# A change to a kernel

A Trainium2 kernel in Tile. Each change is traced through the code before it is run; then its result is given, and at the end why.

## The inputs

The reference program's inputs, by name, type and shape:

~~~text
x: float32 [4, 512, 128, 64]
L0_conv_ln_attn_g: float32 [8192]
L0_conv_ln_attn_b: float32 [8192]
L0_conv_ln_freq_g: float32 [8192]
L0_conv_ln_freq_b: float32 [8192]
L0_conv_ln_time_g: float32 [8192]
L0_conv_ln_time_b: float32 [8192]
L0_conv_Wk: float32 [8192, 64]
L0_conv_Wv: float32 [8192, 64]
L0_conv_Wr: float32 [8192, 64]
L0_conv_Wo: float32 [64, 8192]
L0_conv_w_decay: float32 [64]
L0_conv_freq_W: float32 [64, 64, 3]
L0_conv_freq_b: float32 [64]
L0_conv_time_W: float32 [8192, 1, 3]
L0_conv_time_b: float32 [8192]
L0_conv_time_ln_g: float32 [8192]
L0_conv_time_ln_b: float32 [8192]
L0_conv_ffn_W1: float32 [64, 256]
L0_conv_ffn_b1: float32 [256]
L0_conv_ffn_W2: float32 [256, 64]
L0_conv_ffn_b2: float32 [64]
L1_conv_w_real: float32 [64, 128, 128]
L1_conv_w_imag: float32 [64, 128, 128]
~~~

## The kernel

This version passes the check below. Parts that the changes do not touch are left out, as marked.

~~~python
from contextlib import ExitStack, nullcontext
import numpy as np
import concourse.bass as bass
import concourse.tile as tile
from concourse import mybir
from concourse.masks import make_identity
from concourse._compat import with_exitstack
F32 = mybir.dt.float32
AF = mybir.ActivationFunctionType
ALU = mybir.AluOpType
PSUM = bass.MemoryType.PSUM
DRAM = bass.MemoryType.DRAM
P = 128
T = 512
NF = 128
H = 64
D = NF * H
NCH = D // P
SL = 512
NS = D // SL
NPR = NCH // 2
NT = T // P
S = 64
FF = 4 * H
M = 128
KMA = 25
HALO = KMA // 2
TURN = 16
MODES = np.concatenate([np.arange(0, M, 4), np.arange(2, M, 4), np.arange(1, M, 2)])
HALVES = np.arange(D).reshape(-1, 2, 2, 2, H)
HALVES[:, 1] = HALVES[:, 1, :, ::-1].copy()
HALVES = HALVES.reshape(D)
EPS = 1e-5
# ... lines 34 to 60 left out
):
    B = x.shape[0]
    dram = ctx.enter_context(tc.tile_pool(name="dram", bufs=1, space=DRAM))
    x4 = [dram.tile([T, D], F32, tag=f"x4_{b}", name=f"x4_{b}") for b in range(B)]
    after = layer0(tc, dram, x, xt, vecs, wkvr, wo, wdec, wconv, fbias, w1, fb1, w2, fb2, x4)
    layer1(tc, x4, wri, dftv, dftu, dftd, dfte, idfte, idfto, avg, avgh, out, after)
@with_exitstack
def layer0(ctx, tc, dram, x, xt, vecs, wkvr, wo, wdec, wconv, fbias, w1, fb1, w2, fb2, x4):
    nc = tc.nc
    B = x.shape[0]
    x2d = [dram.tile([NCH, P, T], F32, tag=f"x2_{b}", name=f"x2_{b}") for b in range(B)]
    tod = [dram.tile([NCH, P, T], F32, tag=f"to_{b}", name=f"to_{b}") for b in range(B)]
    cgd = dram.tile([NCH, 2, P], F32, tag="cgd", name="cgd")
    decay = ctx.enter_context(tc.tile_pool(name="decay", bufs=1))
    fr = ctx.enter_context(tc.tile_pool(name="fr", bufs=3))
    wxp = ctx.enter_context(tc.tile_pool(name="wxp", bufs=2))
    const = ctx.enter_context(tc.tile_pool(name="const", bufs=1))
    bk = ctx.enter_context(tc.tile_pool(name="bk", bufs=2))
    rowp = ctx.enter_context(tc.tile_pool(name="rowp", bufs=1))
    tiny = ctx.enter_context(tc.tile_pool(name="tiny", bufs=2))
    ps_a = ctx.enter_context(tc.tile_pool(name="ps_a", bufs=1, space=PSUM))
    ps_c = ctx.enter_context(tc.tile_pool(name="ps_c", bufs=1, space=PSUM))
    ps_s = ctx.enter_context(tc.tile_pool(name="ps_s", bufs=1, space=PSUM))
    ps_m = ctx.enter_context(tc.tile_pool(name="ps_m", bufs=1, space=PSUM))
    ps_p = ctx.enter_context(tc.tile_pool(name="ps_p", bufs=1, space=PSUM))
    def two(pool, tag):
        return pool.tile([P, 2, SL], F32, tag=tag, name=tag)
    ident = const.tile([P, P], F32, name="ident")
    make_identity(nc, ident)
    mhalf = const.tile([P, NT], F32, name="mhalf")
    nc.gpsimd.memset(mhalf, -0.5)
    ones = const.tile([P, 32], F32, name="ones")
    nc.gpsimd.memset(ones, 1.0)
    pick = const.tile([P, 2], F32, name="pick")
# ... lines 95 to 97 left out
    onesd = const.tile([P, 1], F32, name="onesd")
    nc.gpsimd.memset(onesd, 1.0 / D)
    def load(name, src):
        t = const.tile(list(src.shape), F32, name=name)
        nc.scalar.dma_start(t, src)
        return t
# ... lines 104 to 111 left out
    sel = fr.tile([P, 2, 2, S], F32, name="sel", bufs=1)
    for k in range(2):
        for i in range(2):
            nc.vector.tensor_copy(sel[:, k, i, :], ident[:, k * S : (k + 1) * S])
    nc.scalar.activation(dec, dec, AF.Exp)
    nc.scalar.activation(dec, dec, AF.Exp, scale=-1.0)
    decb = decay.tile([P, T + 2 * P], F32, name="decb")[:, 0:T]
    nc.vector.tensor_copy(decb, dec.to_broadcast([P, T]))
    cgs = [fr.tile([P, P], F32, name=f"cg{k}", bufs=1) for k in range(3)]
    for cg in cgs:
        nc.gpsimd.memset(cg, 0.0)
    at_one = const.tile([P, 2], F32, name="at_one")
    nc.vector.tensor_reduce(at_one[:, 0:1], ident.rearrange("p (q k) -> p q k", k=32)[:, :, 1], mybir.AxisListType.X, ALU.add)
    nc.vector.tensor_scalar(at_one[:, 1:2], at_one[:, 0:1], -1.0, 1.0, ALU.mult, ALU.add)
    cbias = const.tile([P, NCH], F32, name="cbias")
    tb_all = vec[:, TB, :]
    fix = vec[:, G3 : B3 + 1, :].rearrange("p k c -> p c k")
    AHEAD = 14
    halves = [slice(0, H), slice(H, P)]
    def neighbours(q, c):
        return (c - 1, q), (c + 1, 1 - q)
    def rows_of(q, d):
        return 1 - q if d < 0 else q
    def prepare():
        both = rowp.tile([P, SL], F32, tag="rg", name="both")[:, 0:P].rearrange("p (k c) -> p k c", k=2)
        pcs = two(ps_c, "c"), two(ps_m, "m")
        for k, v in ((0, G2), (1, B2)):
            for r in range(2):
                for q in range(2):
# ... lines 141 to 143 left out
                    nc.tensor.matmul(
                        o[:, at], lhsT=wc_sb[:, q, 0:P], rhs=src[:, at], start=q == 0, stop=True,
                        skip_group_check=True,
                    )
                for q in range(2):
                    j = r if q == 0 else 1 - r
                    for d, n in neighbours(q, 0):
                        first, last = 2 * q + j, 2 * q + j + NCH - 4
                        first, last = first + 4 * (first + d < 0), last - 4 * (last + d >= NCH)
                        qn = (first + d) // 2 % 2
                        rs = halves[rows_of(qn, d)]
                        nc.tensor.matmul(
                            pcs[r][halves[n], k, first : last + 1 : 4], lhsT=wc_sb[rs, qn, P:],
                            rhs=vec[rs, v, first + d : last + d + 1 : 4], start=False, stop=True,
                            skip_group_check=True,
                        )
        for r in range(2):
# ... lines 161 to 165 left out
        pg = two(ps_c, "c")
        nc.tensor.transpose(pg[:, 0, 0:P], both.rearrange("p k c -> p (k c)"), ident)
        cgt = rowp.tile([P, SL], F32, tag="state", name="cgt")[:, 0:P]
        nc.vector.tensor_copy(cgt, pg[:, 0, 0:P])
        for k in range(2):
            nc.scalar.dma_start(cgd[:, k, :], cgt[k * NCH : (k + 1) * NCH, :])
        t012 = rowp.tile([P, SL], F32, tag="rg", name="t012")[:, 0 : 3 * NCH].rearrange("p (k c) -> p k c", k=3)
# ... lines 173 to 183 left out
    sums = {}
    def rsqrt(rs, var):
        nc.gpsimd.tensor_scalar(rs, var, EPS, None, ALU.add)
        nc.gpsimd.tensor_tensor(rs, rs, mhalf, ALU.pow)
    def cols(name):
        return tiny.tile([P, NT], F32, tag=name, name=name)
    def spread(ps, col):
        for t in range(NT):
            nc.tensor.matmul(
                ps[:, t * P : (t + 1) * P], lhsT=col[:, t : t + 1].to_broadcast([P, P]), rhs=ident,
                start=True, stop=True,
            )
    def add_up(st, i, pair, squares, first, last):
        for j in range(2):
            for k, src in ((0, pair), (1, squares)):
                q = 2 * j + k
                nc.tensor.matmul(
                    st[32 * q : 32 * q + 32, :], lhsT=ones, rhs=src[:, j, :],
                    start=first, stop=last,
                )
    def finish(st, bank, tag):
        s_sb = rowp.tile([P, SL], F32, tag="s", name="s_sb")
        nc.scalar.copy(s_sb, st)
        yield CHAIN
        pm = bank()
# ... lines 209 to 213 left out
        me = tiny.tile([P, NT, 2], F32, tag=f"me{tag}", name="me")
        nc.vector.tensor_copy(me.rearrange("p t k -> p (t k)"), pm[:, 0 : 2 * NT])
        return me[:, :, 0], me[:, :, 1]
    def moments(mean, square, tag):
        var, rs, mrs = cols(f"var{tag}"), cols(f"rs{tag}"), cols(f"mrs{tag}")
        nc.vector.tensor_tensor(var, mean, mean, ALU.mult)
        nc.vector.tensor_tensor(var, square, var, ALU.subtract)
        rsqrt(rs, var)
        nc.vector.tensor_tensor(mrs, mean, rs, ALU.mult)
        return rs, mrs
    def rows(bank, a, b, names):
        both = rowp.tile([P, 2, SL], F32, tag=names, name=names)
        for k, col in enumerate((a, b)):
            pb = bank()
            spread(pb, col)
            nc.scalar.copy(both[:, k, :], pb)
            yield CHAIN
        return both[:, 0, :], both[:, 1, :]
    def pair_of(row):
        return row.unsqueeze(1).to_broadcast([P, 2, SL])
    def load_x(b, i):
        xp = fr.tile([P, 2, SL], F32, tag="xp", name="xp")
        nc.sync.dma_start(xp, xt[b, 2 * i : 2 * i + 2].rearrange("c p t -> p c t"))
        return xp
    def spare(tag, n):
        if tag in ("wk", "wx"):
            return wxp.tile([P, 2, n], F32, tag=tag, name=tag, bufs=2 if tag == "wk" else 3)
        return fr.tile([P, 2, n], F32, tag=tag, name=tag, bufs=4 if tag == "z" else 3)
    def c_bank():
        return two(ps_c, "c")
    def of_a():
        return two(ps_a, "a")[:, 0, :]
    def of_p():
        return ps_p.tile([P, SL], F32, tag="p", name="p")
    projected = {}
    scanned = {}
    carried = {}
    causal = {}
    scale = {}
    opened = {}
    ahead = {}
    begin = {}
    free_s = [True]
    feeding = [False]
    held = [False]
    narrowly = set()
    last_fetch = [None]
    after = {"sync": []}
    def project(b):
        pa = two(ps_m, "m") if b == 1 else two(ps_a, "a")
        held[0] = b == 1
        if b == 0:
            psum_w = ps_p.tile([P, SL], F32, tag="p", name="psum_w")
        stt = rowp.tile([P, NT, NS, 6], F32, tag="stt", name="stt")
        def token_major(i, xk):
            s, h = i // 2, i % 2 * 2
            nc.sync.dma_start(
                xk, x[b, h * P : (h + 2) * P, s * SL : (s + 1) * SL].rearrange("(t p) d -> p t d", p=P)
            )
            return xk
        def statistics(i, xk):
            s, h = i // 2, i % 2 * 2
            for t in range(2):
                stats = nc.vector.bn_stats(stt[:, h + t, s, :], xk[:, t, :])
                if b > 1:
                    tc.keep_in_program_order(stats)
        def weights(i):
            if i < NPR:
                w = spare("wx", SL).rearrange("p k n -> p (k n)").rearrange("p (c s) -> p c s", c=4)
                nc.sync.dma_start(w, wkvr[2 * i : 2 * i + 4, :, 0 : 4 * S].rearrange("c p s -> p c s"))
                for k in range(2):
                    ws[i + k] = w[:, 2 * k : 2 * k + 2, :]
        def scale_weights(i, wq, pinned=False):
            for j in range(2):
                w = wq[:, j, 0 : 3 * S]
                scaled = nc.vector.tensor_scalar_mul(w, w, vec[:, G1, 2 * i + j : 2 * i + j + 1])
                if pinned:
                    tc.keep_in_program_order(scaled)
        ws, xps, xks = {}, {}, {}
        if b > 1:
            weights(0)
            with tc.issue_after(begin[project]):
                for k in range(2):
                    scale_weights(k, ws[k])
            xps[0] = load_x(b, 0)
        for i in range(NPR):
            first, last = i == 0, i == NPR - 1
            if b > 1:
                xks[i] = token_major(i, two(bk, "sq" if i % 2 else "x2"))
                if i % 2 == 0:
                    weights(i + 2)
                if not last:
                    xps[i + 1] = load_x(b, i + 1)
                wq, xp = ws.pop(i), xps.pop(i)
                for k in (i - 2, NPR - 2, NPR - 1) if last else (i - 2,):
                    if k in xks:
                        statistics(k, xks.pop(k))
            else:
                if b == 0:
                    wq, xk = two(fr, "x1")[:, :, 0 : 4 * S + 3], spare("z", SL)
                else:
                    wq, xk = spare("wk", 4 * S), spare("wx", SL)
                n = 4 * S + 2 * (b == 0)
                nc.sync.dma_start(wq[:, :, 0 : n], wkvr[2 * i : 2 * i + 2, :, 0 : n].rearrange("c p s -> p c s"))
                xp = load_x(b, i)
                xks[i] = token_major(i, xk)
                for k in (i - b, NPR - 1) if last else (i - b,):
                    if k in xks:
                        statistics(k, xks.pop(k))
            if b == 0:
                nc.gpsimd.memset(wq[:, :, n:], 1.0)
                for j in range(2):
                    c = 2 * i + j
                    w = wq[:, j, :]
                    nc.tensor.matmul(
                        psum_w[0 : S + 2, 0 : 4 * S + 3], lhsT=w[:, 3 * S : 4 * S + 2], rhs=w,
                        start=c == 0, stop=c == NCH - 1,
                    )
            if b < 2:
                scale_weights(i, wq)
            for j in range(2):
                for k in range(2):
                    nc.tensor.matmul(
                        pa[:, k, :], lhsT=wq[:, j, k * P : (k + 1) * P], rhs=xp[:, j, :],
                        start=first and j == 0, stop=last and j == 1,
                    )
                if b > 1 and j == 1 and i + 2 < NPR:
                    scale_weights(i + 2, ws[i + 2], True)
                yield 1.0
        kvrg = rowp.tile([P, 2, SL], F32, tag="kvrg", name="kvrg")
        nc.scalar.copy(kvrg, pa)
        held[0] = False
        projected[b] = (kvrg, stt, psum_w) if b == 0 else (kvrg, stt)
    def scan(b):
        kvrg, stt, *left = projected.pop(b)
        bank = of_p if b == 1 else of_a
        rs, sq = cols("rs1"), cols("sq1")
        mean = cols("mean1")
        var = cols("var1")
        mv = tiny.tile([P, NT, 2], F32, tag="mv", name="mv")
        for t in range(NT):
            nc.vector.bn_aggr(mv[:, t, :], stt[:, t, :, :])
        nc.vector.tensor_copy(mean, mv[:, :, 0])
        nc.vector.tensor_tensor(sq, mean, mean, ALU.mult)
        nc.vector.tensor_tensor(sq, sq, mv[:, :, 1], ALU.add)
        nc.vector.tensor_copy(var, mv[:, :, 1])
        rsqrt(rs, var)
        if b == 0:
            psum_w, = left
            w_sb = rowp.tile([P, SL], F32, tag="rg", name="w_sb")
            nc.vector.tensor_copy(w_sb[0 : S + 2, 0 : 4 * S + 3], psum_w[0 : S + 2, 0 : 4 * S + 3])
            twice = rowp.tile([P, SL], F32, tag="state", name="twice")
            t4 = twice[S : S + 2, 0 : 6 * S].rearrange("p (q i s) -> p q i s", i=2, s=S)
            for i in range(2):
                nc.vector.tensor_copy(t4[:, :, i, :], w_sb[S : S + 2, 0 : 3 * S].rearrange("p (q s) -> p q s", s=S))
            pw = bank()
            for q in range(3):
                nc.tensor.matmul(
                    pw[:, 2 * q : 2 * q + 2], lhsT=twice[S : S + 2, 2 * S * q : 2 * S * (q + 1)],
                    rhs=ident[S : S + 2, S : S + 2], start=True, stop=True,
                )
            pq = pw[:, P : P + S + 3]
            nc.tensor.matmul(
                pq, lhsT=sel[0:S, 0, :, :].rearrange("p i s -> p (i s)"), rhs=w_sb[0:S, 3 * S : 4 * S + 3],
                start=True, stop=True,
            )
            gw = sums["gw"] = const.tile([P, 3], F32, name="gw")
            bw = sums["bw"] = const.tile([P, 3], F32, name="bw")
            pw3 = pw[:, 0:6].rearrange("p (q k) -> p q k", k=2)
            nc.vector.tensor_scalar_mul(gw, pw3[:, :, 0], -1.0)
            nc.vector.tensor_copy(bw, pw3[:, :, 1])
            qo = sums["qo"] = const.tile([P, S + 1], F32, name="qo")
            nc.vector.tensor_copy(qo[S:P, 0:S], pq[S:P, 0:S])
            nc.vector.tensor_scalar_mul(qo[S:P, S:], pq[S:P, S + 2 :], 1.0 / D)
        gw, bw, qo = sums["gw"], sums["bw"], sums["qo"]
        rb, mb = yield from rows(bank, rs, mean, "rm" if b > 1 else "rm3")
        if b == 0:
            kv = two(fr, "x1")
        else:
            kv = spare("wx", SL)
        for k in range(2):
            pk = bank()
            nc.tensor.matmul(
                pk, lhsT=sel[:, k, :, :].rearrange("p i s -> p (i s)"), rhs=kvrg[:, 0, :],
                start=True, stop=True,
            )
            nc.vector.scalar_tensor_tensor(kv[:, k, :], mb, gw[:, k : k + 1], pk, ALU.mult, ALU.add)
            nc.vector.tensor_tensor(kv[:, k, :], kv[:, k, :], rb, ALU.mult)
            yield CHAIN
        pr = bank()
        nc.tensor.matmul(
            pr, lhsT=sel[0:S, 0, :, :].rearrange("p i s -> p (i s)"), rhs=kvrg[0:S, 1, :],
            start=True, stop=True,
        )
        rg = rowp.tile([P, SL], F32, tag="rg", name="rg")
        nc.vector.scalar_tensor_tensor(rg, mb, gw[:, 2:3], pr, ALU.mult, ALU.add)
        nc.vector.tensor_tensor(rg, rg, rb, ALU.mult)
        nc.scalar.activation(rg, rg, AF.Sigmoid, bias=bw[:, 2:3])
        nc.vector.tensor_scalar(kv[:, 1, :], kv[:, 1, :], bw[:, 1:2], None, ALU.add)
        nc.vector.scalar_tensor_tensor(kv[:, 0, :], kv[:, 0, :], bw[:, 0:1], kv[:, 1, :], ALU.add, ALU.mult)
        state = rowp.tile([P, SL], F32, tag="state", name="state")
        nc.vector.tensor_tensor_scan(state, decb, kv[:, 0, :], 0.0, ALU.mult, ALU.add)
        rst = rowp.tile([P, SL], F32, tag="rst", name="rst", bufs=2)
        nc.vector.tensor_tensor(rst, rg, state, ALU.mult)
        yield CHAIN
        pq = bank()
        nc.tensor.matmul(pq[S:P, :], lhsT=qo[S:P, 0:S], rhs=rst[S:P, :], start=True, stop=True)
        hs = rowp.tile([P, SL], F32, tag="rg", name="hs")
        nc.vector.scalar_tensor_tensor(hs[S:P, :], kvrg[S:P, 1, :], 2.0, pq[S:P, :], ALU.mult, ALU.add)
        nc.vector.tensor_tensor(hs[S:P, :], hs[S:P, :], rst[S:P, :], ALU.mult)
        yield CHAIN
        pe = bank()
        for t in range(NT):
            tt = slice(t * P, (t + 1) * P)
            nc.tensor.matmul(pe[:, t : t + 1], lhsT=rst[S:P, tt], rhs=qo[S:P, S:], start=True, stop=True)
            nc.tensor.matmul(pe[:, NT + t : NT + t + 1], lhsT=hs[S:P, tt], rhs=onesd[S:P, :], start=True, stop=True)
        mean2 = cols("mean2")
        nc.vector.tensor_tensor(mean2, pe[:, 0:NT], mean, ALU.add)
        nc.vector.tensor_tensor(sq, pe[:, NT : 2 * NT], sq, ALU.add)
        rs, mrs = moments(mean2, sq, 2)
        scanned[b] = rst, rs, mrs
        yield CHAIN
    def attend_and_convolve(b):
        rst, rs, mrs = scanned.pop(b)
        rb, mb = yield from rows(of_a, rs, mrs, "rm4" if b == 1 else "rm")
        whole = b == 0
        if not whole:
            nc.vector.tensor_scalar(mb, mb, at_one[:, 1:2], at_one[:, 0:1], ALU.mult, ALU.add)
        x1s, zs, ws, waiting = {}, {}, {}, {}
        def attend(i):
            xp = load_x(b, i)
            wo_sb = fr.tile([P, P], F32, tag="wo", name="wo_sb")
            nc.sync.dma_start(wo_sb, wo[:, i, :])
            at = two(ps_a, "a")
            for j in range(2):
                for hs in halves:
                    nc.tensor.matmul(
                        at[hs, j, :], lhsT=wo_sb[halves[j], hs], rhs=rst[halves[j], :], start=True, stop=True
                    )
            x1 = x1s[i] = fr.tile([P, 2, SL], F32, tag="x1", name="x1")
            nc.vector.tensor_tensor(x1, at, xp, ALU.add)
            z = fr.tile([P, 2, SL], F32, tag="z", name="z", bufs=4)
            for j in range(2):
                zs[2 * i + j] = z[:, j, :]
            nc.vector.tensor_tensor(z, x1, pair_of(rb), ALU.mult)
            if whole:
                nc.vector.tensor_tensor(z, z, pair_of(mb), ALU.subtract)
        def scaled(i):
            for j in range(2 * (not whole)):
                at = H * (j ^ i % 2)
                nc.sync.dma_start(cgs[i % 3][at : at + 2, :], cgd[2 * i + j])
            wcs = fr.tile([P, 2, P + H], F32, tag="wcs", name="wcs")
            for j in range(2):
                c = 2 * i + j
                ws[c] = wcs[:, j, :]
                nc.scalar.mul(wcs[:, j, :], wc_sb[:, i % 2, :], vec[:, G2, c : c + 1])
        def convolve(i):
            cv = c_bank() if i % 2 or held[0] else two(ps_m, "m")
            for j in range(2 * (not whole)):
                rs = halves[j ^ i % 2]
                for hs in halves:
                    nc.tensor.matmul(
                        cv[hs, j, :], lhsT=cgs[i % 3][rs, hs], rhs=mb[rs, :], start=True, stop=False
                    )
            def own(start):
                for j in range(2):
                    c = 2 * i + j
                    nc.tensor.matmul(cv[:, j, :], lhsT=ws[c][:, 0:P], rhs=zs[c], start=start, stop=True, skip_group_check=whole)
            edge = whole and i in (0, NPR - 1)
            if edge:
                own(True)
            for j in range(2):
                c = 2 * i + j
                for n, h in neighbours(i % 2, c):
                    if 0 <= n < NCH:
                        rs = halves[rows_of(n // 2 % 2, n - c)]
                        nc.tensor.matmul(
                            cv[halves[h], j, :], lhsT=ws[n][rs, P:], rhs=zs[n][rs, :],
                            start=whole and not edge, stop=whole, skip_group_check=whole,
                        )
            if not edge:
                own(False)
            if whole:
                for j in range(2):
                    c = slice(2 * i + j, 2 * i + j + 1)
                    nc.scalar.activation(cv[:, j, :], cv[:, j, :], AF.Gelu_apprx_tanh, bias=cbias[:, c])
            else:
                nc.scalar.activation(cv, cv, AF.Gelu_apprx_tanh)
            x2 = two(bk, "x2")
            whole_x2 = nc.vector.tensor_tensor(x2, cv, x1s.pop(i), ALU.add)
            if i == NPR - 2:
                begin[project] = whole_x2.ins
            nc.gpsimd.dma_start(x2d[b][2 * i : 2 * i + 2].rearrange("c p t -> p c t"), x2)
            sq2 = bk.tile([P, 2, SL], F32, tag="sq", name="sq2")
            nc.scalar.activation(sq2, x2, AF.Square)
            for c in (2 * i - 2, 2 * i - 1):
                zs.pop(c, None)
                ws.pop(c, None)
            if i + 2 < NPR:
                scaled(i + 2)
            waiting[i] = x2, sq2
        for i in range(NPR + 3):
            while begin[attend_and_convolve] < b + (min(i, 3) - 3) / 4:
                yield BLOCKED
            if i < 2:
                scaled(i)
            if i < NPR:
                attend(i)
                yield 1.0
            if 1 < i < NPR + 2:
                convolve(i - 2)
                yield 5.0
            while i == 3 and feeding[0]:
                yield BLOCKED
            if i == 3:
                st = ps_s.tile([P, SL], F32, tag="s", name="st")
                free_s[0] = False
            if i > 2:
                add_up(st, i - 3, *waiting.pop(i - 3), i == 3, i == NPR + 2)
                yield 1.0
            if b == 0 and i >= NPR and i < NPR + 2:
                begin[attend_and_convolve] = b + (0.25 if i == NPR else 0.75)
        begin[attend_and_convolve], free_s[0] = b + 1, True
        mean3, sq3 = yield from finish(st, of_a, 3)
        carried[b] = moments(mean3, sq3, 3)
    def fetch(tag, src, b, i):
        t = bk.tile([P, 2, SL], F32, tag=tag, name=tag, bufs=3 if tag == "kx" else 2)
        last_fetch[0] = nc.sync.dma_start(t, src[b][2 * i : 2 * i + 2].rearrange("c p t -> p c t"))
        return t
    def normed(b, i, x2, xr, rb, mb, pinned=False):
        nc.sync.dma_start(x2, x2d[b][2 * i : 2 * i + 2].rearrange("c p t -> p c t"))
        first = nc.vector.tensor_tensor(xr, x2, pair_of(rb), ALU.mult)
        if pinned:
            tc.keep_in_program_order(first)
        nc.vector.tensor_tensor(xr, xr, pair_of(mb), ALU.subtract)
    def tapped(b, i, xr, to, pinned=False):
        for j in range(2):
            c = slice(2 * i + j, 2 * i + j + 1)
            nc.scalar.activation(
                to[:, j, :], xr[:, j, :], AF.Identity, bias=tb_all[:, c], scale=vec[:, W2, c]
            )
            for k, w in ((1, W1), (2, W0)):
                tap = nc.vector.scalar_tensor_tensor(
                    to[:, j, k:], xr[:, j, : SL - k], vec[:, w, c], to[:, j, k:], ALU.mult, ALU.add
                )
                if pinned and j == 0 and k == 1:
                    tc.keep_in_program_order(tap)
        cc = slice(2 * i, 2 * i + 2)
        nc.gpsimd.tensor_tensor(to[:, :, 0:2], to[:, :, 0:2], fix[:, cc, :], ALU.add)
        nc.gpsimd.dma_start(tod[b][cc].rearrange("c p t -> p c t"), to)
    def convolve_ahead(b, bank):
        rb, mb = yield from rows(bank, *carried[b], "rm3")
        ahead[b] = rb, mb
        for i in range(AHEAD):
            xr = spare("x1", SL)
            normed(b, i, xr, xr, rb, mb, True)
            yield
            tapped(b, i, xr, spare("z", SL), True)
            yield
    def convolve_time(b):
        bank = of_a if b == B - 1 else of_p
        made = AHEAD if b in ahead else 0
        moment = carried.pop(b)
        if made:
            rb, mb = ahead.pop(b)
        else:
            rb, mb = yield from rows(bank, *moment, "rm" if b == B - 1 else "rm3")
        st = bank()
        waiting, added = [], 0
        n = NPR - made
        for k in range(n + 2):
            while waiting and waiting[0][0] == k - 2:
                add_up(st, 0, *waiting.pop(0)[1:], added == 0, added == NPR - 1)
                added += 1
            if k < n:
                if b == B - 1:
                    x2, xr, to, sq = spare("xp", SL), spare("x1", SL), spare("z", SL), two(bk, "sq")
                else:
                    x2 = bk.tile([P, 2, SL], F32, tag="kx", name="x2", bufs=3)
                    xr, to = two(bk, "kd"), bk.tile([P, 2, SL], F32, tag="k3", name="to", bufs=3)
                    sq = bk.tile([P, 2, SL], F32, tag="sq4", name="sq4", bufs=2)
                normed(b, made + k, x2, xr, rb, mb, made > 0 and k < 4)
                tapped(b, made + k, xr, to)
                nc.scalar.activation(sq, to, AF.Square)
                waiting.append((k, to, sq))
                i = k * made // n
                if i != (k + 1) * made // n:
                    to = fetch("kh", tod, b, i)
                    sq = bk.tile([P, 2, SL], F32, tag="mid", name="sq5", bufs=4)
                    nc.scalar.activation(sq, to, AF.Square)
                    waiting.append((k, to, sq))
            yield 7.0 * (NPR + 2) / (n + 2)
        mean, sq = yield from finish(st, bank, 4)
        causal[b] = moments(mean, sq, 4)
        if b == B - 1:
            yield CHAIN
    def residual(b, i):
        rb, mb = scale[b]
        x2 = fetch("kx", x2d, b, i)
        to = fetch("kh", tod, b, i)
        d = two(bk, "kd")
        nc.vector.tensor_tensor(d, to, pair_of(rb), ALU.mult)
        nc.vector.tensor_tensor(d, d, pair_of(mb), ALU.subtract)
        return x2, d
    def add_residual(b, i, x2, d):
        x3 = spare("z", SL) if b == B - 1 and i < 2 else bk.tile([P, 2, SL], F32, tag="k3", name="x3", bufs=3)
        for j in range(2):
            c = slice(2 * i + j, 2 * i + j + 1)
            tc.keep_in_program_order(nc.scalar.activation(
                d[:, j, :], d[:, j, :], AF.Identity, bias=vec[:, B4, c], scale=vec[:, G4, c]
            ))
        nc.vector.tensor_tensor(x3, d, x2, ALU.add)
        return x3
    def open_feed(b):
        last = b == B - 1
        scale[b] = yield from rows(of_a if last else of_p, *causal.pop(b), "rm3" if last else "rm4")
        opened[b] = {}
        for i in range(2):
            opened[b][i] = add_residual(b, i, *residual(b, i))
            yield CHAIN
    def feed_forward(b):
        x3s = opened.pop(b)
        mids, x4s, obs, sums2 = {}, {}, {}, {}
        lag = 1 if b + 2 < B else 2
        turn = [0]
        while not free_s[0]:
            yield BLOCKED
        feeding[0] = True
        def unit():
            turn[0] ^= 1
            return two(ps_m, "m") if turn[0] else c_bank()
        def widen(i, q):
            x3 = x3s[i]
            pm = unit()
            for h in range(2):
                for j in range(2):
                    nc.tensor.matmul(
                        pm[halves[j], h, :], lhsT=w1_sb[halves[h], q * H : (q + 1) * H], rhs=x3[halves[h], j, :],
                        start=True, stop=True,
                    )
            mid = mids[i, q] = bk.tile([P, 2, SL], F32, tag="mid", name="mid", bufs=4)
# ... lines 655 to 657 left out
        def narrow(i, q):
            if q == 0:
                sums2[i] = of_p(), ps_s.tile([P, SL], F32, tag="s", name="pb")
            mid = mids.pop((i, q))
            for h in range(2):
                for j in range(2):
                    nc.tensor.matmul(
                        sums2[i][j][halves[h], :], lhsT=w2_sb[halves[j], q, :], rhs=mid[halves[j], h, :],
                        start=q == 0, stop=q == 3,
                    )
# ... lines 668 to 673 left out
            else:
                x4s[i] = [bk.tile([P, SL], F32, tag="x4t", name="x4t", bufs=3) for _ in range(2)]
            for j, pa in enumerate(sums2.pop(i)):
                summed = nc.vector.scalar_tensor_tensor(x4s[i][j], pa, fb2_sb, x3[:, j, :], ALU.add, ALU.add)
            if i == NPR - 3:
                after["vector"] = summed.ins
        def store(i):
            pt = unit()
            for j, x4t in enumerate(x4s.pop(i)):
                for t in range(NT):
                    nc.tensor.transpose(pt[:, j, t * P : (t + 1) * P], x4t[:, t * P : (t + 1) * P], ident)
            s = i // 2
            if i % 2 == 0:
                obs[s] = bk.tile([P, NT, SL], F32, tag="ob", name="ob")
            o = obs[s][:, :, i % 2 * 2 * P : (i % 2 + 1) * 2 * P].rearrange("p t (j w) -> p j t w", j=2)
            pt = pt.rearrange("p j (t w) -> p j t w", t=NT)
            if i % 2:
                for h in range(2):
                    nc.scalar.copy(o[:, :, :, halves[1 - h]], pt[:, :, :, halves[h]])
                nc.gpsimd.dma_start(
                    x4[b][:, s * SL : (s + 1) * SL].rearrange("(t p) d -> p t d", p=P), obs.pop(s)
                )
            else:
                nc.scalar.copy(o, pt)
        early = None
        done = 0.0
# ... lines 700 to 702 left out
        for i in range(NPR + lag):
            if i >= lag:
                store(i - lag)
            for q in range(4):
                done += quarter
                if i < NPR:
                    if q < 2:
                        widen(i, q + 2)
                    elif i + 1 < NPR:
                        widen(i + 1, q - 2)
                    if i + 2 < NPR and q == 1:
                        coming = residual(b, i + 2)
                        if b == B - 1 and i % 4 == 2:
                            after["sync"].append(last_fetch[0].ins)
                    if i + 2 < NPR and q == 3:
                        x3s[i + 2] = add_residual(b, i + 2, *coming)
                    narrow(i, q)
                if q == 3 and b + 2 < B and i > 1:
                    early = early or convolve_ahead(b + 1, lambda: unit()[:, 0, :])
                    next(early, None)
                if q == 3 or narrowly:
                    yield done
                    done = 0.0
        feeding[0] = False
    CHAIN = 6.0
    BLOCKED = -1.0
    def run(b, stages):
        for stage, share in stages:
            for weight in stage(b):
                if weight == CHAIN or stage is attend_and_convolve:
                    narrowly.add((stage, b))
                elif weight != BLOCKED:
                    narrowly.discard((stage, b))
                yield BLOCKED if weight == BLOCKED else weight * share / whole[stage]
            narrowly.discard((stage, b))
    def in_turn(leads, *pairs):
        at, running = [0.0, 0.0], [None, None]
        def step(k):
            n = int(at[k])
            b, *stages = pairs[n][k]
            if running[k] is None:
                first = stages[0][0]
                if first in needed and b not in needed[first]:
                    return False
                running[k] = run(b, stages)
            share = next(running[k], None)
            if share == BLOCKED:
                return False
            if share is None:
                running[k] = None
# ... lines 753 to 756 left out
        while min(at) < len(pairs):
            n = int(at[0])
            lead = leads[n] + (leads[n + 1] - leads[n]) * (at[0] - n) if n < len(pairs) else 0.0
            k = 1 if at[1] < at[0] + lead else 0
            if at[k] >= len(pairs) or not step(k):
                step(1 - k)
    def nothing(b):
        yield 1.0
    J, Z, A, C, O, F = project, scan, attend_and_convolve, convolve_time, open_feed, feed_forward
# ... lines 766 to 788 left out
def layer1(ctx, tc, x4, wri, dftv, dftu, dftd, dfte, idfte, idfto, avg, avgh, out, after):
    nc = tc.nc
    B = len(x4)
    CG = 4
    G = 2
    dft = ctx.enter_context(tc.tile_pool(name="dft", bufs=1))
    slabs = ctx.enter_context(tc.tile_pool(name="slabs", bufs=2))
    io = ctx.enter_context(tc.tile_pool(name="io", bufs=2))
    const = ctx.enter_context(tc.tile_pool(name="const1", bufs=1))
    spec = ctx.enter_context(tc.tile_pool(name="spec", bufs=1))
    ps = ctx.enter_context(tc.tile_pool(name="ps", bufs=4, space=PSUM))
    def load(pool, eng, name, src):
        t = pool.tile(list(src.shape), F32, name=name)
        eng.dma_start(t, src)
        return t
# ... lines 804 to 811 left out
    NG = H // CG
    NP = G * NS // 2
    def pair():
        return ps.tile([P, 2, SL], F32, tag="a", name="a", bufs=2)
    def bank():
        return ps.tile([P, SL], F32, tag="b", name="b", bufs=4)
    def by_c(row):
        return row.rearrange("p (a c l) -> p a l c", c=H, l=2)
    def by_n(row):
        return row.rearrange("p (a l c) -> p a l c", c=H, l=2)
    def by_f(row):
        return row.rearrange("p (a l c) -> p c a l", c=H, l=2)
    def slab(b, s):
        xin = slabs.tile([P, NT, SL], F32, tag="big", name="xin", bufs=5)
        nc.sync.dma_start(
            xin, x4[b][:, s * SL : (s + 1) * SL].rearrange("(c p) d -> p c d", p=P)
        )
        return xin
    def shifted_blocks(b, g, i):
        xin = slabs.tile([P, 2, 2 * SL], F32, tag="big", name="xin", bufs=5)
        c = slice(g * 2 * SL, (g + 1) * 2 * SL)
        later = x4[b][P - TURN : T - TURN, c].rearrange("(c p) d -> p c d", p=P)
        if i == 0:
            nc.sync.dma_start(xin[TURN:P, 0, :], x4[b][0 : P - TURN, c])
            nc.sync.dma_start(xin[0:TURN, 0, :], x4[b][T - TURN : T, c])
            nc.sync.dma_start(xin[:, 1, :], later[:, 1, :])
        else:
            nc.sync.dma_start(xin, later[:, 0:3:2, :])
        return xin
    def behind(b, n, ins):
        return tc.issue_after(ins) if b == 0 and n < 5 else nullcontext()
    def butterflies(b0, n):
        b, g = divmod(n, NS // 2)
        b += b0
        edge = io.tile([P, SL], F32, tag="edge", name="edge")
        us, vs, ts = [], [], []
        made = None
        two = 1 if g == NS // 4 else 2
# ... lines 850 to 854 left out
        for i, xin in enumerate(xins):
            at = 2 * g + i
            if i == 0:
                sides = [xin[0 : 2 * TURN, 0, k * SL : (k + 1) * SL] for k in range(2)]
                with behind(b, at, after["scalar"]):
                    for k, q in ((0, 32), (1, H), (1, H + 32)):
                        nc.scalar.copy(edge[q : q + 2 * TURN, :], sides[k])
            v = slabs.tile([P, 2, SL], F32, tag="uv1", name="v")
            u = io.tile([P, 2, SL], F32, tag="uv0", name="u")
# ... lines 864 to 870 left out
        for op in (ALU.add, ALU.subtract):
            t = io.tile([P, 2, SL], F32, tag="ev", name="ev")
# ... lines 873 to 877 left out
    def products(b0, n, xf, two, edge, first, us, vs, ts):
# ... lines 879 to 883 left out
        for i in range(2):
            for k in range(2):
                for r in range(2):
                    h = 1 - r
                    nc.tensor.matmul(
                        pf[k][r][h * H : (h + 1) * H, :], lhsT=dftd_sb[:, i, r, :], rhs=vs[i][:, k, :],
                        start=(i == 0), stop=False,
                    )
        for i in range(2 * (2 - two)):
            for r in range(2):
                nc.tensor.matmul(
                    pf[1][r][r * H : (r + 1) * H, :], lhsT=dftu_sb[:, i, r, :], rhs=us[i][:, 1, :],
                    start=(i == 0), stop=False,
                )
        for k in range(two):
            for i in range(2):
                for r in range(2):
                    q = r * H + i * H // 2
                    nc.tensor.matmul(
                        pf[k][r][q : q + H // 2, :], lhsT=dftv_sb[:, i, r, :], rhs=ts[i][:, k, :],
                        start=True, stop=False,
                    )
        for k in range(2):
            for r in range(2):
                at = slice(k * H + 32 * r, k * H + 32 * r + 2 * TURN)
                for h in range(2):
                    hs = slice(h * H, (h + 1) * H)
                    nc.tensor.matmul(
                        pf[k][r][hs, :], lhsT=dfte_sb[at, hs], rhs=edge[at, :] if k + r else first,
                        start=False, stop=True,
                    )
        for k in range(2):
            s = 2 * g + k
            slab_of = xf[:, :, :, b, 4 * s : 4 * s + 4]
            copy = nc.vector.tensor_copy if k == 1 and n == NP - 1 else nc.scalar.copy
            copy(slab_of[:, 0], by_f(pf[k][0]))
            for h in range(2):
                rows, turned = slice(h * H, (h + 1) * H), slice((1 - h) * H, (2 - h) * H)
                copy(slab_of[rows, 1], by_f(pf[k][1][turned]))
    def transform(b0, xf, pair0):
        for n in range(NP):
            *_, made = pair0 if n == 0 else butterflies(b0, n)
            products(b0, n, xf, *made)
        return made[-1][1]
    def mix(xf, last):
        N = G * NF
# ... lines 930 to 932 left out
        def fetch_weights(g):
            w = ws[g] = slabs.tile([P, 4, CG, M], F32, tag="big", name="w", bufs=5)
            nc.sync.dma_start(w[:, 0:2], wri[:, g])
            return w
        def load_weights(g):
            w = fetch_weights(g)
            nc.gpsimd.tensor_tensor(w[:, 2], w[:, 0], w[:, 1], ALU.subtract)
            nc.gpsimd.tensor_tensor(w[:, 3], w[:, 0], w[:, 1], ALU.add)
        def differ(g):
            d = ds[g] = slabs.tile([P, CG, N], F32, tag="uv1", name="d")
            c = slice(CG * g, CG * g + CG)
            nc.vector.tensor_tensor(d, xc[:, 0, c], xc[:, 1, c], ALU.subtract)
        def common(g):
# ... lines 946 to 951 left out
            first = io.tile([P, 2, SL], F32, tag="uv0", name="first")
            other = io.tile([P, 2, SL], F32, tag="ev", name="other")
            for at in range(4):
                nc.scalar.copy(first[at * q : (at + 1) * q], pk[at // 2 * q : (at // 2 + 1) * q])
            nc.scalar.copy(other[0:H], pk[H:P])
            turns[g] = pk, (first, other)
        def whole(g, k, terms, y, c):
            for i, parts in enumerate(terms):
                for at, (r, of, m) in enumerate(parts[k]):
                    nc.tensor.matmul(
                        y[at * q : (at + 1) * q, c % 2 * N : (c % 2 + 1) * N],
                        lhsT=ws[g][:, of, c, m * q : (m + 1) * q], rhs=xc[:, r, CG * g + c, :],
                        start=i == 0, stop=i + 1 == len(terms),
                    )
        quads = (((0, 0), (1, 0), (0, 1), (1, 1)), ((0, 2), (0, 3), (1, 2), (1, 3)))
        def own(g):
            terms = [[[(r, 2 + r, m) for r, m in part] for part in quads]]
            py = pys[g] = [[bank(), bank()] for _ in range(2)]
            for k in range(2):
                for c in range(CG):
                    whole(g, k, terms, py[k][c // 2], c)
        def alone(g):
            terms = [[[(0, r, m) for r, m in part] for part in quads], [[(1, 2 - 2 * r, m) for r, m in part] for part in quads]]
            py = [[bank(), bank()] for _ in range(2)]
            for k in range(2):
                for c in range(CG):
                    whole(g, k, terms, py[k][c // 2], c)
            for k in range(2):
                for j in range(2):
                    nc.scalar.copy(
                        xc[:, k, CG * g + 2 * j : CG * g + 2 * j + 2].rearrange("p c n -> p (c n)"), py[k][j]
                    )
        def second_turn(g):
            pk, (_, other) = turns[g]
            turned[g] = nc.vector.tensor_copy(other[H:P], pk[H:P])
        def join(g, ks=(0, 1)):
            for k in ks:
                turn = turns[g][1][k]
                for j in range(2):
                    y = xc[:, k, CG * g + 2 * j : CG * g + 2 * j + 2].rearrange("p c n -> p (c n)")
                    joined[g] = nc.vector.tensor_tensor(y, pys[g][k][j], turn[:, j, :], ALU.add)
        w = fetch_weights(0)
        nc.gpsimd.tensor_scalar(w[:, 2], w[:, 1], -1.0, 0.0, ALU.mult, ALU.add)
        gate = io.tile([1, 1], F32, tag="gate", name="gate", bufs=1)
# ... lines 996 to 1024 left out
    def invert(b0, xf, ahead):
        halves, blocks = {}, {}
        def even_waves(n):
            evs = pair()
            for h in range(2):
                hs = slice(h * H, (h + 1) * H)
                nc.tensor.matmul(evs[:, h, :], lhsT=idfte_sb[hs, :], rhs=slab_of(n)[hs, 0], start=True, stop=True)
            return evs
        def slab_of(n):
            b, s = divmod(n, NS)
            return xf[:, :, :, b, 4 * s : 4 * s + 4].rearrange("p r c a l -> p r a c l")
        def odd_waves(n):
            ods = pair()
            for i in range(2):
                nc.tensor.matmul(ods[:, i, :], lhsT=idfto_sb[:, i, :], rhs=slab_of(n)[:, 1], start=True, stop=True)
            return ods
        def join(n, evs, ods):
            even = io.tile([P, 2, SL], F32, tag="ev", name="even")
            two = io.tile([P, SL], F32, tag="even", name="two")
            nc.scalar.copy(two, evs[:, 1, :])
            halves[n] = []
            for i, op in enumerate((ALU.add, ALU.subtract)):
                nc.vector.tensor_tensor(even[:, i, :], evs[:, 0, :], two, op)
            for i in range(2):
                pm = (slabs if i else io).tile([P, 2, SL], F32, tag=f"uv{i}", name="pm")
                for k, op in enumerate((ALU.add, ALU.subtract)):
                    nc.vector.tensor_tensor(pm[:, k, :], even[:, i, :], ods[:, i, :], op)
                halves[n].append(pm)
        def fetch(n):
            b, s = divmod(n, NS)
            c = slice(s * SL, (s + 1) * SL)
            xin = slab(b0 + b, s)
            halo = io.tile([P, SL], F32, tag="edge", name="halo")
# ... lines 1058 to 1065 left out
        def within(n, js):
            xin, _, po = blocks[n]
            if n == G * NS - 1:
                po += [whole[:, k, :] for whole in (pair(), pair()) for k in range(2)]
            for j in js:
                if n < G * NS - 1:
                    po.append(bank())
                nc.tensor.matmul(po[j], lhsT=avg_sb[:, j, :], rhs=xin[:, j, :], start=True, stop=False)
        def across(n):
            b, s = divmod(n, NS)
            xin, halo, po = blocks.pop(n)
            for j in range(NT):
                at = slice(32 * j, 32 * j + (HALO if j in (0, NT - 1) else 2 * HALO))
                nc.tensor.matmul(po[j], lhsT=avgh_sb[at, :], rhs=halo[at, :], start=False, stop=True)
            pm = halves.pop(n)
            begun = None
            for j in (1, 3, 0, 2):
                with tc.issue_after(begun.ins) if begun else nullcontext():
                    nc.vector.tensor_tensor(by_n(xin[:, j, :]), by_n(po[j]), by_c(pm[j % 2][:, j // 2, :]), ALU.add)
                if j == 3 and n == G * NS - 1:
                    begun = next(ahead)
            nc.gpsimd.dma_start(
# ... lines 1088 to 1105 left out
    with tc.manual_schedule(engines={nc.tensor.engine}):
        ahead = butterflies(0, 0)
        for b0 in range(0, B, G):
            xf = spec.tile([P, 2, H, G, NF // 2, 2], F32, tag="xf", name="xf")
# ... lines 1110 to 1126 left out
    at = np.concatenate([np.arange(T - TURN, T), np.arange(TURN)])
# ... lines 1128 to 1136 left out
    tiles = [slice(i * P, (i + 1) * P) for i in range(NT)]
# ... lines 1138 to 1140 left out
        at = [t for t in range(s.start - HALO, s.start) if t >= 0]
# ... lines 1142 to 1155 left out
    def cols(v):
        return v[HALVES].reshape(NCH, P).T
# ... lines 1158 to 1190 left out
def kernel(**inputs):
# ... lines 1192 to 1195 left out
    arrays = _inputs(x, given)
    nc = _bacc.Bacc("TRN2", target_bir_lowering=False, num_devices=1)
    args = [nc.dram_tensor(f"in_{n}", v.shape, F32, kind="ExternalInput").ap() for n, v in arrays.items()]
    args.append(nc.dram_tensor("out_0", (x.shape[0], T, D), F32, kind="ExternalOutput").ap())
# ... lines 1200 to 1204 left out
~~~

## The check

Each version is built for the chip and then run in the instruction-level simulator with its race detector on. The run must end, and the outputs must be finite and agree with the reference within bounds. A version can fail by a data race, a semaphore race, a deadlock, NaN or inf, wrong values, a read of memory that it has not written, or a refusal by the build. The simulator fills memory that was never written with NaN and refuses most reads of bytes that still belong to an earlier tile. Tile gives a tile its slot at its first write; tiles of one tag take their slots in the order in which the code first writes them, while other ready work may be reordered; a deadlock over slots is found when the kernel is built.

## Change 1, to the kernel above

~~~diff
--- before.py
+++ after.py
@@ -445,13 +445,20 @@
             wo_sb = fr.tile([P, P], F32, tag="wo", name="wo_sb")
             nc.sync.dma_start(wo_sb, wo[:, i, :])
             at = two(ps_a, "a")
+            summed = b == 1 and i % 3 == 1
+            for j in range(2 * summed):
+                nc.tensor.matmul(at[:, j, :], lhsT=ident, rhs=xp[:, j, :], start=True, stop=True, skip_group_check=True)
             for j in range(2):
                 for hs in halves:
                     nc.tensor.matmul(
-                        at[hs, j, :], lhsT=wo_sb[halves[j], hs], rhs=rst[halves[j], :], start=True, stop=True
+                        at[hs, j, :], lhsT=wo_sb[halves[j], hs], rhs=rst[halves[j], :], start=not summed, stop=True,
+                        skip_group_check=summed,
                     )
             x1 = x1s[i] = fr.tile([P, 2, SL], F32, tag="x1", name="x1")
-            nc.vector.tensor_tensor(x1, at, xp, ALU.add)
+            if summed:
+                nc.scalar.copy(x1, at)
+            else:
+                nc.vector.tensor_tensor(x1, at, xp, ALU.add)
             z = fr.tile([P, 2, SL], F32, tag="z", name="z", bufs=4)
             for j in range(2):
                 zs[2 * i + j] = z[:, j, :]
~~~

### Trace

1. Hunk, in diff order.
 - `summed = b == 1 and i % 3 == 1`: a Python bool, local to `attend`.
 - New matmuls: `lhsT=ident` [128,128], `rhs=xp[:, j, :]` [128,512], into `at[:, j, :]`, with start and stop True and the group check skipped. They touch tag "a" (ps_a, one slot, 2 x 2 KiB = two banks) and tag "xp".
 - The `wo_sb` matmuls take `start=not summed`.
 - `x1` (fr, tag "x1", 3 slots) is written by `nc.scalar.copy(x1, at)` instead of the Vector add.

2. Which trips change? For b=1: i=0 gives 0, i=1 gives 1, i=2 gives 2, i=4 gives 1. NPR = 64/2 = 32, so the set is 1, 4, ..., 31, and i=31 is the last trip. For other b, `range(2 * False)` is empty and `start=not False` is True: the old path exactly.

3. Names and writers. `ident` is built by `make_identity` at the top of layer0 and is only read afterwards in the printed lines. `xp` is filled in full, both j, by `load_x(b, i)` on the first line of `attend`, and Tile makes the matmul wait for that DMA. Both operands are F32 in SBUF, and 512 output columns fill one bank. Legal.

4. Value. ident.T @ xp[:, j] is xp[:, j], partition for partition, so bank j holds what the add took from `xp`. The zeros of `ident` multiply finite input, so no NaN arises. The data is F32 and `spread` already multiplies by `ident`. Only rounding differs, because the sum starts from x.

5. Do the written bits hold? Bank 0: the ident matmul with start clears the bits over four quadrants and sets all 512 columns. Bank 1: the same, and its start touches bank 1 only, because the Trainium skill's PSUM page limits the zero region to the bank of the output. Then j=0 writes at[0:64, 0] and at[64:128, 0] with start False, which adds in each quadrant; j=1 does the same in bank 1. No start comes between, so no partial sum is lost. Each element receives x plus one product, as required.

6. Could the adding matmuls run before the ident ones? They overlap in bytes and are all TensorE; the Trainium skill's TensorE page says matmuls start and end in program order, only weight loads being pulled ahead. Tile records the write-after-write dependence too. Order holds.

7. Row tiles: may different row tiles meet in one bank? The `wo_sb` matmuls of bank j use only rows `halves[j]`, so bank 0 sees rows 0-63 and bank 1 rows 64-127. The ident matmul uses all 128 rows, so it shares array rows with each later tile rather than running beside it as a separate row tile. Bank 1 also has the two j=0 matmuls between its ident write and its adds. The collision between TensorE writes that the PSUM page describes is between distinct row tiles of one tiling mode; this pair is not one.

8. Group check. `start=False` after a group already stopped would be a complaint for a checker; `skip_group_check=summed` is set on those, and the ident pair has True. The edge case of `convolve` (`own(True)`, then start False with the check skipped) has the same form and bit logic.

9. ScalarE copy: `at` [128,2,512] F32 in PSUM to SBUF, all of `x1`. ScalarE may read PSUM, and `nc.scalar.copy(kvrg, pa)` has the same shape. It reads after the last matmul through Tile's dependence. `z` and the later `whole_x2` read `x1` on VectorE, a cross-engine wait that Tile adds.

10. Slots. The "a" slot was freed by the Vector add and is now freed by the copy; the next user (`at` of i+1, or `of_a`) waits for it. The "xp" slot is freed by the ident matmuls. Both releases lie earlier in program order than the next tile of the tag. No tile is added, so no space grows.

11. Deadlock question: TensorE now waits for `xp`. Its load is written before the `wo_sb` load, for which TensorE waits anyway. The slot it needs is that of the third earlier xp tile, whose readers (matmuls of `project`, an earlier add or earlier ident matmuls) precede it in the code. `x1`'s first write moves to ScalarE, where pinned activations of `add_residual` live; every edge still points forward in program order, since the copy needs earlier matmuls and an `x1` slot whose earlier readers precede it in the code. `in_turn` and `step` are partly left out, but the change adds no yield and alters no flag. No cycle.

12. Weighing: the riskiest access is the start=False accumulation in `at`. It closes through `start=True` over `at[:, j, :]`, which covers all partitions and columns of that bank in order. The group-check treatment and the row-tile mix leave small doubt. The forecast is a pass.

Verdict before the run: it passes the check (chance of passing: 91 in 100).

### Result

The version passed the check. It also gave the right result on a Trainium2 chip.

## Why change 1 passed

A near version failed with a data race:

~~~text
PsumBankConflict: PSUM bank conflict (core 0): PE WRITE(a_2553) and the earlier PE WRITE(a_2553) both use PSUM bank 0, partitions 64-95, and nothing orders them: the earlier instruction is PE instruction #857 and engine PE is only synchronized with PE instructions through #847. PSUM collision: two Tensor Engine matmuls from different row tiles (stationary operands at SBUF partitions 0 and 64, tiling mode 64x64) write the same PSUM bank quadrant (partitions 64-127 and 64-127) without ordering. The PE array runs different row tiles of one tiling mode concurrently; on trn2 this is NRT error 1004 (PSUM_COLLISION) at 4 or more fp32 columns per matmul and silently wrong sums at 1-2 columns.
[cut]
~~~

From that version to this one:

~~~diff
--- before.py
+++ after.py
@@ -447,14 +447,14 @@
             at = two(ps_a, "a")
             summed = b == 1 and i % 3 == 1
+            for j in range(2 * summed):
+                nc.tensor.matmul(at[:, j, :], lhsT=ident, rhs=xp[:, j, :], start=True, stop=True, skip_group_check=True)
             for j in range(2):
                 for hs in halves:
                     nc.tensor.matmul(
-                        at[hs, j, :], lhsT=wo_sb[halves[j], hs], rhs=rst[halves[j], :], start=True, stop=not summed
+                        at[hs, j, :], lhsT=wo_sb[halves[j], hs], rhs=rst[halves[j], :], start=not summed, stop=True,
+                        skip_group_check=summed,
                     )
             x1 = x1s[i] = fr.tile([P, 2, SL], F32, tag="x1", name="x1")
             if summed:
-                for j in range(2):
-                    for hs in halves:
-                        nc.tensor.matmul(at[hs, j, :], lhsT=ident[hs, hs], rhs=xp[hs, j, :], start=False, stop=True)
                 nc.scalar.copy(x1, at)
             else:
~~~

The place most likely to break is a PSUM bank written by two row tiles. In the near version, bank 0 of `at` gets `wo_sb[halves[0], hs]` from SBUF partitions 0-63. Later `ident[hs, hs]` with `xp[hs, 0, :]` writes `at[64:128, 0, :]` from partitions 64-127. That matches the message: row tiles at 0 and 64, mode 64x64, bank 0, partitions 64-127. The message gives no source lines, so the pair is likely this one. By the code, bank 1 would mirror it at `at[0:64, 1, :]` (not run separately).

The passing version multiplies by the whole `ident`, a 128-row operand, before the small matmuls. Afterwards bank j sees only rows `halves[j]`, so no two row tiles of one mode share a bank. The rule that different row tiles must not write one bank at once is on the PSUM skill page and in the message; "one tiling mode" is also in both.

The sum holds by the bits: `start=True` over `at[:, j, :]` sets every column in four quadrants of that bank, and the later `start=not summed` is False, so each 64x64 matmul adds onto x. The copy then reads the finished sum. The simulator and the chip both gave the right result.

The trace in hindsight. Step 7 decided it: bank 0 takes rows 0-63 and bank 1 rows 64-127 after the full `ident` write. Step 5 supplied the accumulation argument. Step 6, "Order holds", leans on program order and on a dependence that Tile records, but between two TensorE matmuls Tile adds nothing beyond queue order, which the PSUM page does not let stand for different row tiles; step 7 closes that. Recounted: NPR is 32 and i = 1, 4, ..., 31 gives 11 summed trips; the bank is 512 columns, 2 KiB. Step 11 rests partly on left-out `in_turn` and `step`. The passes settle the doubts of step 12, the group check and the full-array matmul followed by 64-row ones.

To carry over. When a residual is added by an identity matmul into a PSUM bank that row-tiled matmuls also write, list the SBUF start partition of each stationary operand for each bank. Slices of one tiling mode with different start rows must not meet in one bank quadrant unordered.
